# A change to a kernel

A Trainium2 kernel in Tile for eight cores. Each change is traced through the code before it is run; then its result is given, and at the end why.

## The inputs

From the reference program:

~~~python
kernel_name = 'mk_sandwich_d1_jaxref_r8_2d8a92'
~~~

The reference program's inputs, by name, type and shape, before any split over the cores:

~~~text
L0_attn_x: bfloat16 [2, 1024, 128]
L0_attn_w_in: bfloat16 [384, 128]
L0_attn_kernel_offsets: bfloat16 [16, 16]
L0_attn_kernel_amplitudes: bfloat16 [16, 16]
L0_attn_kernel_sharpness: bfloat16 [16, 16]
L0_ffn_ln1_w: bfloat16 [128]
L0_ffn_ln1_b: bfloat16 [128]
L0_ffn_w_qkv: bfloat16 [128, 384]
L0_ffn_w_proj: bfloat16 [128, 128]
L0_ffn_ln2_w: bfloat16 [128]
L0_ffn_ln2_b: bfloat16 [128]
L0_ffn_gate_w: bfloat16 [128, 8]
L0_ffn_gate_b: bfloat16 [8]
L0_ffn_w1: bfloat16 [8, 128, 512]
L0_ffn_w2: bfloat16 [8, 512, 128]
~~~

## The kernel

This version passes the check below.

~~~python
import numpy as np
import ml_dtypes
import concourse.bass as bass
from concourse import mybir
from contextlib import ExitStack
F32 = mybir.dt.float32
BF = mybir.dt.bfloat16
U32 = mybir.dt.uint32
ACT = mybir.ActivationFunctionType
ALU = mybir.AluOpType
H, L, B = 16, 1024, 2
EPS = 1e-5
SC = 1.0 / np.sqrt(8.0)
NE, HID = 8, 512
NREL = 1152
WLEN = 136
THRESH = 2048
GROUPS = [list(range(8))]
def input_shard_spec():
    return {}
def _bf_table():
    t = np.zeros((128, 128 + 128), np.float32)
    t[:, 0:128] = np.eye(128)
    t[:, 128:256] = np.eye(128)[::-1]
    return t.astype(ml_dtypes.bfloat16)
def _f32_table():
    t = np.zeros((128, 128 + 8 + 8 + 2 + 16), np.float32)
    p = np.arange(128)
    t[:, 0:128] = np.eye(128)
    t[p, 128 + p // 16] = 1.0
    t[:, 136:144] = np.arange(8)[None, :]
    t[p, 146 + p // 8] = 1.0
    t[:, 144] = (p // 8) % 2 == 0
    t[:, 145] = (p // 8) % 2 == 1
    return t
def kernel(tc, ins, outs):
    nc = tc.nc
    ins = {k: v[tuple(slice(None) for _ in v.shape)] for k, v in ins.items()}
    x = ins["L0_attn_x"]
    out = outs[0]
    with ExitStack() as es:
        const = es.enter_context(tc.tile_pool(name="const", bufs=1))
        esw = es.enter_context(ExitStack())
        sm = esw.enter_context(tc.tile_pool(name="sm", bufs=3))
        wk = esw.enter_context(tc.tile_pool(name="wk", bufs=2))
        esp = es.enter_context(ExitStack())
        dr = es.enter_context(tc.tile_pool(name="dr", bufs=1, space=bass.MemoryType.DRAM))
        psO = esp.enter_context(tc.tile_pool(name="psO", bufs=2, space=bass.MemoryType.PSUM))
        psM = esp.enter_context(tc.tile_pool(name="psM", bufs=2, space=bass.MemoryType.PSUM))
        ess = es.enter_context(ExitStack())
        pp = ess.enter_context(tc.tile_pool(name="pp", bufs=16))
        psS = ess.enter_context(tc.tile_pool(name="psS", bufs=2, space=bass.MemoryType.PSUM))
        psT = []
        es.enter_context(tc.manual_schedule(engines={mybir.EngineType.PE, mybir.EngineType.Activation, mybir.EngineType.DVE}))
        pid_sp = nc.sync.partition_id()
        pid_act = nc.scalar.partition_id()
        pid_pool = nc.gpsimd.partition_id()
        xa0 = const.tile([128, 8, 128], BF, name="xa0")
        xq = [const.tile([128, 128], BF, name=f"xq{b}") for b in range(B)]
        xk1 = const.tile([128, 128], BF, name="xk1")
        ctab = const.tile([128, 256], BF, name="ctab")
        ftab = const.tile([128, 162], F32, name="ftab")
        win = const.tile([128, 3, 128], BF, name="win")
        kp3 = const.tile([128, 3, 2], BF, name="kp3")
        wqkv = const.tile([128, 384], BF, name="wqkv")
        wproj = const.tile([128, 128], BF, name="wproj")
        gw = const.tile([128, 8], BF, name="gw")
        w1 = const.tile([128, NE, HID], BF, name="w1")
        w2 = const.tile([128, 4, NE, 128], BF, name="w2")
        ln1 = const.tile([128, 2], BF, name="ln1")
        ln2 = const.tile([128, 2], BF, name="ln2")
        ln2w = const.tile([128, 128], BF, name="ln2w")
        ln2b = const.tile([128, 128], BF, name="ln2b")
        gb = const.tile([128, 8], BF, name="gb")
        btab = nc.inline_tensor(_bf_table(), name="btabd")
        ftabd = nc.inline_tensor(_f32_table(), name="ftabd")
        def load_kp(i, n):
            with nc.allow_non_contiguous_dma(reason="tiny"):
                nc.sync.dma_start(out=kp3[:, i, :], in_=ins[f"L0_attn_kernel_{n}"].flatten().rearrange("(g p) -> p g", p=128))
        load_kp(0, "offsets")
        load_kp(1, "sharpness")
        nc.scalar.dma_start(out=xq[0][:], in_=x[0, bass.ds(pid_act * 128, 128), :])
        nc.sync.dma_start(out=xa0[:], in_=x[0].rearrange("(p k) d -> p k d", k=8))
        nc.sync.dma_start(out=ctab[:], in_=btab[:, :])
        nc.sync.dma_start(out=win[:], in_=ins["L0_attn_w_in"].rearrange("(t e) d -> e t d", e=128))
        load_kp(2, "amplitudes")
        nc.sync.dma_start(out=ftab[:], in_=ftabd[:, :])
        nc.sync.dma_start(out=xq[1][:], in_=x[1, bass.ds(pid_sp * 128, 128), :])
        nc.sync.dma_start(out=xk1[:], in_=x[1].rearrange("(p k) d -> p k d", k=8)[:, bass.ds(pid_sp, 1), :].rearrange("p o d -> p (o d)"))
        def load_rest():
            nc.sync.dma_start(out=wqkv[:], in_=ins["L0_ffn_w_qkv"])
            with nc.allow_non_contiguous_dma(reason="tiny"):
                nc.sync.dma_start(out=ln1[:, 0:1], in_=ins["L0_ffn_ln1_w"].unsqueeze(1))
                nc.sync.dma_start(out=ln1[:, 1:2], in_=ins["L0_ffn_ln1_b"].unsqueeze(1))
                nc.sync.dma_start(out=ln2[:, 0:1], in_=ins["L0_ffn_ln2_w"].unsqueeze(1))
                nc.sync.dma_start(out=ln2[:, 1:2], in_=ins["L0_ffn_ln2_b"].unsqueeze(1))
            nc.sync.dma_start(out=wproj[:], in_=ins["L0_ffn_w_proj"])
            nc.sync.dma_start(out=gw[:], in_=ins["L0_ffn_gate_w"])
            nc.sync.dma_start(out=ln2w[:], in_=ins["L0_ffn_ln2_w"].unsqueeze(0).to_broadcast([128, 128]))
            nc.sync.dma_start(out=ln2b[:], in_=ins["L0_ffn_ln2_b"].unsqueeze(0).to_broadcast([128, 128]))
            nc.sync.dma_start(out=gb[:], in_=ins["L0_ffn_gate_b"].unsqueeze(0).to_broadcast([128, 8]))
        def load_moe():
            nc.sync.dma_start(out=w1[:], in_=ins["L0_ffn_w1"].rearrange("e d h -> d e h"))
            for e in range(NE):
                nc.sync.dma_start(out=w2[:, :, e, :], in_=ins["L0_ffn_w2"][e].rearrange("(c p) d -> p c d", p=128))
        ident = ctab[:, 0:128]
        rev = ctab[:, 128:256]
        identf = ftab[:, 0:128]
        m8 = ftab[:, 128:136]
        iota8 = ftab[:, 136:144]
        hmask = ftab[:, 146:162]
        hm = ftab[:, 144:146]
        m16 = ftab[:, 128:136]
        nhalf = const.tile([128, 8], F32, name="nhalf")
        nc.gpsimd.memset(nhalf[:], -0.5)
        base8 = const.tile([128, 8], F32, name="base8")
        nc.gpsimd.iota(base8[:], pattern=[[128, 8]], base=-1023, channel_multiplier=0, allow_small_or_imprecise_dtypes=True)
        mybase = const.tile([128, 1], F32, name="mybase")
        nc.gpsimd.tensor_copy(mybase[:], base8[:, bass.ds(pid_pool, 1)])
        nfi = const.tile([128, NREL], F32, name="nfi")
        nc.gpsimd.iota(nfi[:], pattern=[[1, NREL]], base=0, channel_multiplier=0, allow_small_or_imprecise_dtypes=True)
        warm = const.tile([128, 640], BF, name="warm")
        nc.vector.memset(warm[:], 0.0)
        warm1 = const.tile([128, 128], BF, name="warm1")
        nc.vector.memset(warm1[:], 1.0)
        def warm_pe(ps, n):
            for _ in range(n):
                nc.tensor.matmul(ps[:].rearrange("p a q -> p (a q)")[:, 0:512], warm[:, 0:128], warm[:, 128:640], start=True, stop=True)
        def rsq(out_ap, ve_ap):
            nc.gpsimd.tensor_tensor(out=out_ap, in0=ve_ap, in1=nhalf[:, 0:ve_ap.shape[1]], op=ALU.pow)
        def stats(src, tag, scale=None):
            st = sm.tile([128, 6], F32, name="st" + tag, tag="st" + tag)
            nc.vector.bn_stats(out=st[:], in_=src)
            mv = sm.tile([128, 2], F32, name="mv" + tag, tag="mv" + tag)
            nc.vector.bn_aggr(out=mv[:], in_=st[:])
            return mv
        nb = const.tile([128, 2], F32, name="nb")
        nsh = const.tile([128, 2], F32, name="nsh")
        ampf = const.tile([128, 2], F32, name="ampf")
        A = const.tile([128, 2, 8], BF, name="A")
        G = const.tile([128, 2, NREL], BF, name="G")
        nc.vector.tensor_scalar(out=nb[:], in0=kp3[:, 0, :], scalar1=-1.0, scalar2=mybase[:], op0=ALU.mult, op1=ALU.add)
        nc.vector.scalar_tensor_tensor(out=nsh[:], in0=kp3[:, 1, :], scalar=-1.0, in1=kp3[:, 1, :], op0=ALU.mult, op1=ALU.min)
        for g in range(2):
            sq = wk.tile([128, NREL], F32, name="sq")
            nc.scalar.activation(sq[:], nfi[:], ACT.Square, bias=nb[:, g:g + 1])
            nc.scalar.activation(G[:, g, :], sq[:], ACT.Exp, scale=nsh[:, g:g + 1])
        W = const.tile([128, 8, WLEN, 2], BF, name="W")
        E = const.tile([128, 8, 9, 2], BF, name="E")
        def bias_mm():
            bp = psM.tile([128, 9, 16], F32, name="bp", tag="m")
            Gv = G[:].rearrange("p g (n c) -> p g n c", c=9)
            for g in range(2):
                for c in range(9):
                    nc.tensor.matmul(bp[:, c, 8 * g:8 * g + 8], Gv[:, g, :, c], A[:, g, :], start=True, stop=True)
            return bp
        def bias_tail(bp):
            nc.scalar.activation(E[:].rearrange("p a c b -> p c a b"), bp[:].rearrange("p c (a b) -> p c a b", b=2), ACT.Exp)
            Ed = dr.tile([8, NREL, 2], BF, name="Ed")
            with nc.allow_non_contiguous_dma(reason="36 byte rows"):
                nc.sync.dma_start(out=Ed[:].rearrange("a (p c) b -> p a (c b)", c=9), in_=E[:].rearrange("p a c b -> p a (c b)"))
            src = Ed[:]
            ap = bass.AP(tensor=src.tensor, offset=src.offset, ap=[[16, 128], [2 * NREL, 8], [1, 2 * WLEN]])
            nc.sync.dma_start(out=W[:].rearrange("p a m b -> p a (m b)"), in_=ap)
        def make_qbd(qT_ps, tag):
            q2 = wk.tile([128, 128, 2], BF, name="q2")
            nc.vector.tensor_tensor(out=q2[:], in0=qT_ps.unsqueeze(2).to_broadcast([128, 128, 2]), in1=hm.unsqueeze(1).to_broadcast([128, 128, 2]), op=ALU.mult)
            q = const.tile([128, 8, 256], BF, name="qbd" + tag)
            q2f = q2[:].rearrange("p q b -> p (q b)")
            def part(lo, hi):
                for a in range(lo, hi):
                    nc.vector.tensor_scalar(out=q[:, a, :], in0=q2f, scalar1=m8[:, a:a + 1], scalar2=None, op0=ALU.mult)
            return q, part
        wT = const.tile([128, 3, 128], BF, name="wT")
        def ln_pre(srcs):
            n = len(srcs)
            st = wk.tile([128, 6, 6], F32, name="pst", bufs=4)
            mv = wk.tile([128, 6, 2], F32, name="pmv", bufs=4)
            for k in range(n):
                nc.vector.bn_stats(out=st[:, k, :], in_=srcs[k])
            for k in range(n):
                nc.vector.bn_aggr(out=mv[:, k, :], in_=st[:, k, :])
            rs = wk.tile([128, 6], F32, name="prs", bufs=4)
            ve = wk.tile([128, 6], F32, name="pve", bufs=4)
            nc.vector.tensor_scalar_add(ve[:, 0:n], mv[:, 0:n, 1], EPS)
            rsq(rs[:, 0:n], ve[:, 0:n])
            return mv, rs
        def ln_apply(srcs, mv, rs, engs):
            xn = wk.tile([128, 3, 128], BF, name="xn", bufs=3)
            for k in range(len(srcs)):
                engs[k].tensor_scalar(out=xn[:, k, :], in0=srcs[k], scalar1=mv[:, k, 0:1], scalar2=rs[:, k:k + 1], op0=ALU.subtract, op1=ALU.mult)
            return xn
        def ln_T(xn, mats):
            n = len(mats)
            tpx = psM.tile([128, 3, 128], BF, name="tpx", tag="m")
            xT = wk.tile([128, 3, 128], BF, name="xT", bufs=3)
            for k in range(n):
                nc.tensor.transpose(tpx[:, k, :], xn[:, k, :], mats[k])
            nc.vector.tensor_copy(xT[:, 0:n, :], tpx[:, 0:n, :])
            return xT
        KT0 = const.tile([128, 8, 128], BF, name="KT0")
        Vx0 = const.tile([128, 8, H, 9], BF, name="Vx0")
        nc.gpsimd.memset(Vx0[:, :, :, 8:9], 1.0)
        pay = []
        for i in range(3):
            t = const.tile([128, 272], BF, name=f"pay{i}")
            nc.gpsimd.memset(t[:, 128:272].rearrange("p (h d) -> p h d", d=9)[:, :, 8:9], 1.0)
            pay.append(t)
        ev = [const.tile([128, 8, 272], BF, name=f"ev{i}") for i in range(3)]
        def kv0_mm(xT, i0, n):
            kv = psM.tile([128, 4, 128], F32, name="kv", tag="m")
            nc.tensor.matmul(kv[:, 0:n, :], wT[:, 0, :], xT[:, i0:i0 + n, :], start=True, stop=True)
            for j in range(n):
                nc.tensor.matmul(kv[:, 2 + j, :], xT[:, i0 + j, :], wT[:, 1, :], start=True, stop=True)
            return kv
        def kv0_k(kv, k0, n):
            nc.vector.tensor_copy(KT0[:, k0:k0 + n, :], kv[:, 0:n, :])
        def kv0_v(kv, k0, n):
            nc.vector.tensor_copy(Vx0[:, k0:k0 + n, :, 0:8], kv[:, 2:2 + n, :].rearrange("p k (h d) -> p k h d", d=8))
        def prep_pair(g, mv, rs, engs):
            xn = ln_apply([xa0[:, 2 * g, :], xa0[:, 2 * g + 1, :]], mv, rs, engs)
            yield
            if g > 1:
                yield
            xT = ln_T(xn, [rev, rev])
            yield
            kv = kv0_mm(xT, 0, 2)
            kv0_k(kv, 2 * g, 2)
            kv0_v(kv, 2 * g, 2)
            yield
        def kvq_pay(i, kT_lhs, kT_rhs, v_lhs, v_rhs, q_lhs, q_rhs, tag):
            kv = psM.tile([128, 3, 128], F32, name="kvq", tag="m")
            nc.tensor.matmul(kv[:, 0, :], kT_lhs, kT_rhs, start=True, stop=True)
            nc.tensor.matmul(kv[:, 1, :], v_lhs, v_rhs, start=True, stop=True)
            nc.tensor.matmul(kv[:, 2, :], q_lhs, q_rhs, start=True, stop=True)
            nc.vector.tensor_copy(pay[i][:, 0:128], kv[:, 0, :])
            nc.vector.tensor_copy(pay[i][:, 128:272].rearrange("p (h d) -> p h d", d=9)[:, :, 0:8], kv[:, 1, :].rearrange("p (h d) -> p h d", d=8))
            with tc.collective(replica_groups=GROUPS, shared_outs=[ev[i][:]], sems=1) as cc:
                (recv,) = cc.sems
                inc = cc.remote_dma_broadcast_einops(ev[i][:], pay[i][:], remote_sem=recv, repeat="R p f -> S p R f")
                cc.wait_inc(recv, inc, acquire=[ev[i][:]])
            return make_qbd(kv[:, 2, :], tag)
        qbds = {}
        def prep_b1(mv, rs):
            xn = ln_apply([xq[1][:], xk1[:]], mv, rs, [nc.vector, nc.vector])
            yield
            xT = ln_T(xn, [ident, rev])
            yield
            q, part = kvq_pay(0, wT[:, 0, :], xT[:, 1, :], xT[:, 1, :], wT[:, 1, :], wT[:, 2, :], xT[:, 0, :], "11")
            yield
            part(0, 4)
            yield
            part(4, 8)
            qbds[1] = q
            yield
        o_t, s_t, p_t = {}, {}, {}
        def kt_of(i):
            a, kt = i // 16, (i % 16) // 2
            return KT0[:, kt, :] if a == 0 else ev[a - 1][:, kt, 0:128]
        def v_of(i):
            a, kt = i // 16, (i % 16) // 2
            return Vx0[:, kt, :, :] if a == 0 else ev[a - 1][:, kt, 128:272].rearrange("p (h d) -> p h d", d=9)
        def qk_exp(i):
            half = i % 2
            s = psS.tile([128, 4, 256], F32, name="s", tag="s")
            q = qbds[i // 16]
            for gg in range(2):
                c = 4 * half + 2 * gg
                nc.tensor.matmul(s[:, 2 * gg:2 * gg + 2, :], kt_of(i), q[:, c:c + 2, :], start=True, stop=True)
            p = pp.tile([128, 4, 128, 2], BF, name="p", tag="p")
            nc.scalar.activation(p[:].rearrange("p a q b -> p a (q b)"), s[:], ACT.Exp, scale=float(SC))
            p_t[i] = p
        def mult(i, eng=None):
            half, kt = i % 2, (i % 16) // 2
            sh = 7 - kt
            (eng or nc.vector).tensor_tensor(out=p_t[i][:], in0=p_t[i][:], in1=W[:, 4 * half:4 * half + 4, sh:sh + 128, :], op=ALU.mult)
        def av(i):
            a, half = i // 16, i % 2
            if i % 16 == 0:
                o_t[a] = psO.tile([128, H, 9], F32, name="o", tag="o")
            p = p_t.pop(i)
            for hh in range(8):
                h = 8 * half + hh
                nc.tensor.matmul(
                    o_t[a][:, h, :], p[:, hh // 2, :, hh % 2], v_of(i)[:, h, :],
                    start=(i % 16 == 0 and hh == 0), stop=(i % 16 == 15 and hh == 7), skip_group_check=True,
                )
        flags = const.tile([128, 2, 208], F32, name="flags")
        def in_range(src_ap, c0, lo, hi):
            n = src_ap.shape[1]
            nc.gpsimd.tensor_scalar(out=flags[:, 0, c0:c0 + n], in0=src_ap, scalar1=lo, scalar2=None, op0=ALU.is_ge)
            nc.gpsimd.tensor_scalar(out=flags[:, 1, c0:c0 + n], in0=src_ap, scalar1=hi, scalar2=None, op0=ALU.is_le)
        def normalize(a, dt):
            o = o_t[a]
            li = const.tile([128, H], F32, name=f"li{a}")
            nc.vector.reciprocal(li[:], o[:, :, 8])
            in_range(li[:], 16 * a, 1e-30, 1e10)
            att = wk.tile([128, 128], dt, name=f"att{a}")
            nc.vector.tensor_tensor(
                out=att[:].rearrange("p (h d) -> p h d", d=8), in0=o[:, :, 0:8],
                in1=li[:].unsqueeze(2).to_broadcast([128, H, 8]), op=ALU.mult,
            )
            return att
        x1s, us = [], []
        ln1f = const.tile([128, 2], F32, name="ln1f")
        def post1(b):
            att = normalize(b, F32)
            yield
            mv = stats(att[:], "a")
            ve = sm.tile([128, 1], F32, name="vea")
            nc.vector.tensor_scalar_add(ve[:], mv[:, 1:2], EPS)
            r = sm.tile([128, 1], F32, name="ra")
            rsq(r[:], ve[:])
            yield
            yield
            z = const.tile([128, 128], F32, name=f"z{b}")
            nc.vector.scalar_tensor_tensor(out=z[:], in0=att[:], scalar=r[:], in1=xq[b][:], op0=ALU.mult, op1=ALU.add)
            mz = stats(z[:], "b")
            ve2 = sm.tile([128, 2], F32, name="veb")
            nc.vector.tensor_scalar(out=ve2[:, 0:1], in0=mz[:, 1:2], scalar1=1.0 + EPS, scalar2=EPS * EPS, op0=ALU.mult, op1=ALU.add)
            nc.vector.tensor_scalar_add(ve2[:, 1:2], mz[:, 1:2], EPS)
            r12 = const.tile([128, 2], F32, name=f"rb{b}")
            rsq(r12[:], ve2[:])
            yield
            yield
            xh = wk.tile([128, 128], BF, name="xh")
            nc.vector.tensor_scalar(out=xh[:], in0=z[:], scalar1=mz[:, 0:1], scalar2=r12[:, 0:1], op0=ALU.subtract, op1=ALU.mult)
            mr = sm.tile([128, 1], F32, name="mr")
            nc.gpsimd.tensor_tensor(out=mr[:], in0=mv[:, 0:1], in1=r[:], op=ALU.mult)
            x1 = const.tile([128, 128], F32, name=f"x1_{b}")
            nc.gpsimd.tensor_scalar(out=x1[:], in0=z[:], scalar1=mr[:], scalar2=None, op0=ALU.subtract)
            u = const.tile([128, 128], F32, name=f"u_{b}")
            nc.gpsimd.tensor_scalar(out=u[:], in0=z[:], scalar1=mz[:, 0:1], scalar2=r12[:, 1:2], op0=ALU.subtract, op1=ALU.mult)
            x1s.append(x1)
            us.append(u)
            yield
            tpu = psM.tile([128, 128], BF, name="tpu", tag="m")
            nc.tensor.transpose(tpu[:], xh[:], ident)
            xnT = wk.tile([128, 128], BF, name="xnT")
            nc.vector.tensor_scalar(out=xnT[:], in0=tpu[:], scalar1=ln1f[:, 0:1], scalar2=ln1f[:, 1:2], op0=ALU.mult, op1=ALU.add)
            yield
            q, part = kvq_pay(1 + b, wqkv[:, 128:256], xnT[:], xnT[:], wqkv[:, 256:384], wqkv[:, 0:128], xnT[:], f"2{b}")
            yield
            part(0, 4)
            yield
            part(4, 8)
            qbds[2 + b] = q
            yield
        gwc = const.tile([128, 8], F32, name="gwc")
        gbias = const.tile([128, 8], F32, name="gbias")
        def gate_consts():
            ln2f = const.tile([128, 2], F32, name="ln2f")
            nc.vector.tensor_copy(ln2f[:], ln2[:])
            gws = wk.tile([128, 8], F32, name="gws")
            nc.vector.tensor_scalar(out=gws[:], in0=gw[:], scalar1=ln2f[:, 0:1], scalar2=None, op0=ALU.mult)
            mean1 = const.tile([128, 128], F32, name="mean1")
            nc.vector.memset(mean1[:], 1.0 / 128)
            bcol = wk.tile([128, 128], F32, name="bcol")
            nc.vector.tensor_copy(bcol[:], ln2f[:, 1:2].to_broadcast([128, 128]))
            gwf = wk.tile([128, 8], F32, name="gwf")
            nc.vector.tensor_copy(gwf[:], gw[:])
            yield
            yield
            cp = psM.tile([128, 2, 8], F32, name="cp", tag="m")
            nc.tensor.matmul(cp[:, 0, :], mean1[:], gws[:], start=True, stop=True)
            nc.tensor.matmul(cp[:, 1, :], bcol[:], gwf[:], start=True, stop=True)
            nc.vector.tensor_tensor(out=gwc[:], in0=gws[:], in1=cp[:, 0, :], op=ALU.subtract)
            nc.vector.tensor_tensor(out=gbias[:], in0=gb[:], in1=cp[:, 1, :], op=ALU.add)
            yield
        def gate_part(b, last, T):
            att = normalize(2 + b, BF)
            yield
            tpy = psM.tile([128, 128], BF, name="tpy", tag="m")
            nc.tensor.transpose(tpy[:], att[:], ident)
            yT = wk.tile([128, 128], BF, name="yT")
            nc.vector.tensor_copy(yT[:], tpy[:])
            yield
            pj = psM.tile([128, 128], F32, name="pj", tag="m")
            nc.tensor.matmul(pj[:], yT[:], wproj[:], start=True, stop=True)
            x2 = const.tile([128, 128], F32, name=f"x2_{b}")
            nc.vector.tensor_tensor(out=x2[:], in0=pj[:], in1=us[b][:], op=ALU.add)
            mv = stats(x2[:], "d")
            ve = sm.tile([128, 1], F32, name="ved")
            nc.vector.tensor_scalar_add(ve[:], mv[:, 1:2], EPS)
            r = sm.tile([128, 1], F32, name="rd")
            rsq(r[:], ve[:])
            yield
            tpf = psM.tile([128, 128], F32, name="tpf", tag="m")
            nc.tensor.transpose(tpf[:], x2[:], identf)
            xfT = wk.tile([128, 128], F32, name="xfT")
            if last:
                nc.scalar.copy(xfT[:], tpf[:])
            else:
                nc.vector.tensor_copy(xfT[:], tpf[:])
            yield
            lg = psM.tile([128, 8], F32, name="lg", tag="m")
            nc.tensor.matmul(lg[:], xfT[:], gwc[:], start=True, stop=True)
            xf = wk.tile([128, 128], F32, name="xf")
            lgs = wk.tile([128, 8], F32, name="lgs")
            nc.vector.scalar_tensor_tensor(out=lgs[:], in0=lg[:], scalar=r[:], in1=gbias[:], op0=ALU.mult, op1=ALU.add)
            mx = wk.tile([128, 8], F32, name="mx")
            nc.vector.max(out=mx[:], in_=lgs[:])
            nc.vector.tensor_scalar(out=xf[:], in0=x2[:], scalar1=mv[:, 0:1], scalar2=r[:], op0=ALU.subtract, op1=ALU.mult)
            ix = wk.tile([128, 8], U32, name="ix")
            nc.vector.max_index(out=ix[:], in_max=mx[:], in_values=lgs[:])
            nc.vector.tensor_tensor(out=xf[:], in0=xf[:], in1=ln2w[:], op=ALU.mult)
            oh = const.tile([128, 8], F32, name=f"oh{b}")
            nc.vector.tensor_tensor(out=oh[:], in0=iota8, in1=ix[:, 0:1].to_broadcast([128, 8]), op=ALU.is_equal)
            xfb = wk.tile([128, 128], BF, name="xfb")
            nc.vector.tensor_tensor(out=xfb[:], in0=xf[:], in1=ln2b[:], op=ALU.add)
            yield
            dg = const.tile([128, 8, 128], BF, name=f"dg{b}")
            for e in range(8):
                if last and e % 3 == 2:
                    nc.scalar.activation(dg[:, e, :], ident, ACT.Copy, scale=oh[:, e:e + 1])
                elif last and e == 7:
                    nc.gpsimd.tensor_scalar(out=dg[:, e, :], in0=ident, scalar1=oh[:, e:e + 1], scalar2=None, op0=ALU.mult)
                else:
                    nc.vector.tensor_scalar(out=dg[:, e, :], in0=ident, scalar1=oh[:, e:e + 1], scalar2=None, op0=ALU.mult)
                if e == 3 and not last:
                    yield
            yield
            if last:
                nc.vector.tensor_reduce(out=fmin[:], in_=flags[:], op=ALU.min, axis=mybir.AxisListType.XY)
            xm = [const.tile([128, 4, 128], BF, name=f"xm{b}_{c}") for c in range(2)]
            for c in range(2):
                xmp = (psT[0].tile([128, 4, 128], F32, name="xmp", tag="t") if last else psM.tile([128, 4, 128], F32, name="xmp", tag="m"))
                nc.tensor.matmul(xmp[:], xfb[:], dg[:, 4 * c:4 * c + 4, :], start=True, stop=True)
                if last and c == 1:
                    nc.scalar.copy(xm[c][:], xmp[:])
                else:
                    nc.vector.tensor_copy(xm[c][:], xmp[:])
                if not last:
                    yield
            T.update(x2=x2, xm=xm, dg=dg, oh=oh)
            yield
        def moe_part(b, T):
            x2, xm, dg = T["x2"], T["xm"], T["dg"]
            hT = []
            for g in range(2):
                hp = psT[0].tile([128, 2, 2, 128], F32, name="hp", tag="t")
                for c in range(2):
                    for e in range(8):
                        nc.tensor.matmul(hp[:, 0, c, :], w1[:, e, 128 * (2 * g + c):128 * (2 * g + c) + 128], xm[e // 4][:, e % 4, :], start=(e == 0), stop=(e == 7))
                    if c == 1:
                        h = wk.tile([128, 2, 128], BF, name=f"hT{g}")
                        nc.scalar.activation(h[:], hp[:, 0, :, :], ACT.Gelu_apprx_tanh)
                        hT.append(h)
                    yield
            yp = [psT[0].tile([128, 4, 128], F32, name=f"yp{i}", tag="t") for i in range(2)]
            ym = []
            for g in range(2):
                for half in range(2):
                    for c in range(2):
                        nc.tensor.matmul(yp[half][:], hT[g][:, c, :], w2[:, 2 * g + c, 4 * half:4 * half + 4, :], start=(g == 0 and c == 0), stop=(g == 1 and c == 1))
                    if g == 1:
                        for k in range(2):
                            t = wk.tile([128, 2, 128], BF, name=f"ym{half}{k}")
                            if b == 1 and k == 1:
                                nc.vector.tensor_copy(t[:], yp[half][:, 2 * k:2 * k + 2, :])
                            else:
                                nc.scalar.copy(t[:], yp[half][:, 2 * k:2 * k + 2, :])
                            ym.append(t)
                    yield
            if b == 1:
                fps = psM.tile([128, 16], F32, name="fps", tag="m")
                nc.tensor.matmul(fps[:], warm1[:], good[0][:, :, 128:130], start=True, stop=True)
                nc.vector.tensor_reduce(out=fsum[:], in_=fps[:], op=ALU.add, axis=mybir.AxisListType.X)
                nc.vector.tensor_copy(fint[:], fsum[:])
            ys = psM.tile([128, 128], F32, name="ys", tag="m")
            for e in range(8):
                nc.tensor.matmul(ys[:], dg[:, e, :], ym[e // 2][:, e % 2, :], start=(e == 0), stop=(e == 7))
            x3 = wk.tile([128, 128], F32, name="x3")
            nc.vector.tensor_tensor(out=x3[:], in0=ys[:], in1=x2[:], op=ALU.add)
            mv = stats(x3[:], "e")
            ve = sm.tile([128, 1], F32, name="vee")
            nc.vector.tensor_scalar_add(ve[:], mv[:, 1:2], EPS)
            r = sm.tile([128, 1], F32, name="re")
            rsq(r[:], ve[:])
            yield
            nc.vector.tensor_scalar(out=x3[:], in0=x3[:], scalar1=mv[:, 0:1], scalar2=r[:], op0=ALU.subtract, op1=ALU.mult)
            w = 130 if b == 0 else 128
            ob = const.tile([128, w], BF, name=f"ob{b}")
            nc.vector.tensor_tensor(out=ob[:, 0:128], in0=x3[:], in1=x1s[b][:], op=ALU.add)
            if b == 0:
                nc.vector.tensor_copy(ob[:, 128:130], fmin[:].to_broadcast([128, 2]))
            og = const.tile([128, 8, w], BF, name=f"og{b}")
            with tc.collective(replica_groups=GROUPS, shared_outs=[og[:]], sems=1) as cc:
                (recv,) = cc.sems
                inc = cc.remote_dma_broadcast_einops(og[:], ob[:], remote_sem=recv, repeat="R (a b) f -> S (R a) b f", sizes={"b": 8})
                cc.wait_inc(recv, inc, acquire=[og[:]])
            nc.sync.dma_start(out=out[b].rearrange("(p k) d -> p k d", k=8), in_=og[:, :, 0:128])
            good.append(og)
            yield
        def fallback():
            with ExitStack() as fs:
                fb = fs.enter_context(tc.tile_pool(name="fb", bufs=1))
                fw = fs.enter_context(tc.tile_pool(name="fw", bufs=1))
                fd = fs.enter_context(tc.tile_pool(name="fd", bufs=1, space=bass.MemoryType.DRAM))
                fp = fs.enter_context(tc.tile_pool(name="fp", bufs=2, space=bass.MemoryType.PSUM))
                fl = fs.enter_context(tc.tile_pool(name="fl", bufs=1, space=bass.MemoryType.PSUM))
                xf_ = x.rearrange("b l d -> (b l) d")
                of_ = out[:, :, :].rearrange("b l d -> (b l) d")
                QT = fb.tile([128, 2048], BF, name="fQT")
                KT = fb.tile([128, 2048], BF, name="fKT")
                V = fb.tile([128, 16, 128], BF, name="fV")
                QM = fb.tile([128, 2048], BF, name="fQM")
                AT = fb.tile([128, 16, 128], F32, name="fAT")
                X1 = fb.tile([128, 16, 128], F32, name="fX1")
                U = fb.tile([128, 16, 128], F32, name="fU")
                BW = fb.tile([128, 1920], F32, name="fBW")
                revf = fb.tile([128, 128], F32, name="frev")
                nc.vector.tensor_copy(revf[:], rev)
                par = fb.tile([16, 3, 16], BF, name="fpar")
                for i, n in enumerate(("offsets", "sharpness", "amplitudes")):
                    nc.gpsimd.dma_start(out=par[:, i, :], in_=ins[f"L0_attn_kernel_{n}"])
                pf = fb.tile([16, 3, 16], F32, name="fpf")
                nc.vector.tensor_scalar(out=pf[:, 0, :], in0=par[:, 0, :], scalar1=-1.0, scalar2=None, op0=ALU.mult)
                nc.vector.scalar_tensor_tensor(out=pf[:, 1, :], in0=par[:, 1, :], scalar=-1.0, in1=par[:, 1, :], op0=ALU.mult, op1=ALU.min)
                nc.vector.tensor_copy(pf[:, 2, :], par[:, 2, :])
                rel = fb.tile([16, 1024], F32, name="frel")
                prof = fb.tile([16, 1024], F32, name="fprof")
                ex = fb.tile([16, 1024], F32, name="fex")
                pd = fd.tile([16, 2048], F32, name="fpd")
                for half in range(2):
                    nc.gpsimd.iota(rel[:], pattern=[[-1, 1024]], base=1023 - 1024 * half, channel_multiplier=0, allow_small_or_imprecise_dtypes=True)
                    nc.vector.memset(prof[:], 0.0)
                    with tc.For_i(0, 16, 1) as k:
                        nc.scalar.activation(ex[:], rel[:], ACT.Square, bias=pf[:, 0, bass.ds(k, 1)])
                        nc.scalar.activation(ex[:], ex[:], ACT.Exp, scale=pf[:, 1, bass.ds(k, 1)])
                        nc.vector.scalar_tensor_tensor(out=prof[:], in0=ex[:], scalar=pf[:, 2, bass.ds(k, 1)], in1=prof[:], op0=ALU.mult, op1=ALU.add)
                    nc.gpsimd.dma_start(out=pd[:, 1024 * half:1024 * half + 1024], in_=prof[:])
                wd = fd.tile([16, 128, 1920], F32, name="fwd")
                src = pd[:]
                nc.gpsimd.dma_start(out=wd[:], in_=bass.AP(tensor=src.tensor, offset=src.offset, ap=[[2048, 16], [1, 128], [1, 1920]]))
                def f_ln(src_ap):
                    st = fw.tile([128, 6], F32, name="fst")
                    nc.vector.bn_stats(out=st[:], in_=src_ap)
                    mv = fw.tile([128, 2], F32, name="fmv")
                    nc.vector.bn_aggr(out=mv[:], in_=st[:])
                    ve = fw.tile([128, 1], F32, name="fve")
                    nc.vector.tensor_scalar_add(ve[:], mv[:, 1:2], EPS)
                    r = fw.tile([128, 1], F32, name="fr")
                    nc.gpsimd.tensor_tensor(out=r[:], in0=ve[:], in1=nhalf[:, 0:1], op=ALU.pow)
                    return mv, r
                def f_apply(dst, src_ap, mv, r):
                    nc.vector.tensor_scalar(out=dst, in0=src_ap, scalar1=mv[:, 0:1], scalar2=r[:], op0=ALU.subtract, op1=ALU.mult)
                def f_qkv(t, xT, xTq, wk_, wv_, wq_):
                    kv = fp.tile([128, 3, 128], F32, name="fkv", tag="fa")
                    nc.tensor.matmul(kv[:, 0, :], wk_, xT, start=True, stop=True)
                    nc.tensor.matmul(kv[:, 1, :], xT, wv_, start=True, stop=True)
                    nc.tensor.matmul(kv[:, 2, :], wq_, xTq, start=True, stop=True)
                    nc.vector.tensor_copy(KT[:, bass.ds(t * 128, 128)], kv[:, 0, :])
                    nc.vector.tensor_copy(V[:, bass.ds(t, 1), :], kv[:, 1:2, :])
                    nc.vector.tensor_copy(QT[:, bass.ds(t * 128, 128)], kv[:, 2, :])
                def f_attention(biased):
                    with tc.For_i(0, 16, 1) as h:
                        if biased:
                            nc.gpsimd.dma_start(out=BW[:], in_=wd[bass.ds(h, 1), :, :].rearrange("o c m -> (o c) m"))
                        nc.vector.tensor_scalar(out=QM[:], in0=QT[:], scalar1=hmask[:, bass.ds(h, 1)], scalar2=None, op0=ALU.mult)
                        for b in range(2):
                            with tc.For_i(0, 8, 1) as tq:
                                S = fl.tile([128, 1024], F32, name="fS", tag="fS")
                                for j in range(2):
                                    nc.tensor.matmul(S[:, 512 * j:512 * j + 512], QM[:, bass.ds(tq * 128 + b * 1024, 128)], KT[:, b * 1024 + 512 * j:b * 1024 + 512 * j + 512], start=True, stop=True)
                                lo = fw.tile([128, 1024], F32, name="flo")
                                if biased:
                                    nc.vector.scalar_tensor_tensor(out=lo[:], in0=S[:], scalar=float(SC), in1=BW[:, bass.ds(tq * (-128) + 896, 1024)], op0=ALU.mult, op1=ALU.add)
                                else:
                                    nc.vector.tensor_scalar(out=lo[:], in0=S[:], scalar1=float(SC), scalar2=None, op0=ALU.mult)
                                mx = fw.tile([128, 1], F32, name="fmx")
                                nc.vector.tensor_reduce(out=mx[:], in_=lo[:], op=ALU.max, axis=mybir.AxisListType.X)
                                nmx = fw.tile([128, 1], F32, name="fnmx")
                                nc.vector.tensor_scalar(out=nmx[:], in0=mx[:], scalar1=-1.0, scalar2=None, op0=ALU.mult)
                                P = fw.tile([128, 1024], BF, name="fP")
                                nc.scalar.activation(P[:], lo[:], ACT.Exp, bias=nmx[:])
                                l = fw.tile([128, 1], F32, name="fl_")
                                nc.vector.tensor_reduce(out=l[:], in_=P[:], op=ALU.add, axis=mybir.AxisListType.X)
                                il = fw.tile([128, 1], F32, name="fil")
                                nc.vector.reciprocal(il[:], l[:])
                                pt = fp.tile([128, 8, 128], BF, name="fpt", tag="fb")
                                for kt in range(8):
                                    nc.tensor.transpose(pt[:, kt, :], P[:, 128 * kt:128 * kt + 128], ident)
                                PT = fw.tile([128, 8, 128], BF, name="fPT")
                                nc.vector.tensor_copy(PT[:], pt[:])
                                o = fp.tile([128, 8], F32, name="fo", tag="fa")
                                for kt in range(8):
                                    nc.tensor.matmul(o[:], PT[:, kt, :], V[:, b * 8 + kt, bass.ds(h * 8, 8)], start=(kt == 0), stop=(kt == 7))
                                nc.vector.tensor_scalar(out=AT[:, bass.ds(tq + b * 8, 1), bass.ds(h * 8, 8)], in0=o[:].unsqueeze(1), scalar1=il[:], scalar2=None, op0=ALU.mult)
                with tc.For_i(0, 16, 1) as t:
                    xt = fw.tile([128, 128], BF, name="fxt")
                    nc.gpsimd.dma_start(out=xt[:], in_=xf_[bass.ds(t * 128, 128), :])
                    mv, r = f_ln(xt[:])
                    xn = fw.tile([128, 128], BF, name="fxn")
                    f_apply(xn[:], xt[:], mv, r)
                    tt = fp.tile([128, 2, 128], BF, name="ftt", tag="fb")
                    nc.tensor.transpose(tt[:, 0, :], xn[:], ident)
                    nc.tensor.transpose(tt[:, 1, :], xn[:], rev)
                    xT = fw.tile([128, 2, 128], BF, name="fxT")
                    nc.vector.tensor_copy(xT[:], tt[:])
                    f_qkv(t, xT[:, 0, :], xT[:, 1, :], wT[:, 0, :], wT[:, 1, :], wT[:, 2, :])
                f_attention(True)
                with tc.For_i(0, 16, 1) as t:
                    xt = fw.tile([128, 128], BF, name="fxt")
                    nc.gpsimd.dma_start(out=xt[:], in_=xf_[bass.ds(t * 128, 128), :])
                    ar = fp.tile([128, 128], F32, name="far", tag="fa")
                    nc.tensor.matmul(ar[:], revf[:], AT[:, bass.ds(t, 1), :].rearrange("p o d -> p (o d)"), start=True, stop=True)
                    at = fw.tile([128, 128], F32, name="fat")
                    nc.vector.tensor_copy(at[:], ar[:])
                    mv, r = f_ln(at[:])
                    x1 = fw.tile([128, 128], F32, name="fx1")
                    f_apply(x1[:], at[:], mv, r)
                    nc.vector.tensor_tensor(out=x1[:], in0=x1[:], in1=xt[:], op=ALU.add)
                    nc.vector.tensor_copy(X1[:, bass.ds(t, 1), :], x1[:].unsqueeze(1))
                    mv, r = f_ln(x1[:])
                    u = fw.tile([128, 128], F32, name="fu")
                    f_apply(u[:], x1[:], mv, r)
                    nc.vector.tensor_copy(U[:, bass.ds(t, 1), :], u[:].unsqueeze(1))
                    mv, r = f_ln(u[:])
                    xn = fw.tile([128, 128], BF, name="fxn")
                    f_apply(xn[:], u[:], mv, r)
                    tt = fp.tile([128, 128], BF, name="ftt2", tag="fb")
                    nc.tensor.transpose(tt[:], xn[:], ident)
                    xT = fw.tile([128, 128], BF, name="fxT2")
                    nc.vector.tensor_scalar(out=xT[:], in0=tt[:], scalar1=ln1f[:, 0:1], scalar2=ln1f[:, 1:2], op0=ALU.mult, op1=ALU.add)
                    f_qkv(t, xT[:], xT[:], wqkv[:, 128:256], wqkv[:, 256:384], wqkv[:, 0:128])
                f_attention(False)
                with tc.For_i(0, 16, 1) as t:
                    yb = fw.tile([128, 128], BF, name="fyb")
                    nc.vector.tensor_copy(yb[:], AT[:, bass.ds(t, 1), :].rearrange("p o d -> p (o d)"))
                    tt = fp.tile([128, 128], BF, name="fty", tag="fb")
                    nc.tensor.transpose(tt[:], yb[:], ident)
                    yT = fw.tile([128, 128], BF, name="fyT")
                    nc.vector.tensor_copy(yT[:], tt[:])
                    pj = fp.tile([128, 128], F32, name="fpj", tag="fa")
                    nc.tensor.matmul(pj[:], yT[:], wproj[:], start=True, stop=True)
                    x2 = fw.tile([128, 128], F32, name="fx2")
                    nc.vector.tensor_tensor(out=x2[:], in0=pj[:], in1=U[:, bass.ds(t, 1), :].rearrange("p o d -> p (o d)"), op=ALU.add)
                    mv, r = f_ln(x2[:])
                    tf = fp.tile([128, 128], F32, name="ftf", tag="fa")
                    nc.tensor.transpose(tf[:], x2[:], identf)
                    xfT = fw.tile([128, 128], F32, name="fxfT")
                    nc.vector.tensor_copy(xfT[:], tf[:])
                    lg = fp.tile([128, 8], F32, name="flg", tag="fa")
                    nc.tensor.matmul(lg[:], xfT[:], gwc[:], start=True, stop=True)
                    lgs = fw.tile([128, 8], F32, name="flgs")
                    nc.vector.scalar_tensor_tensor(out=lgs[:], in0=lg[:], scalar=r[:], in1=gbias[:], op0=ALU.mult, op1=ALU.add)
                    m8x = fw.tile([128, 8], F32, name="fm8")
                    nc.vector.max(out=m8x[:], in_=lgs[:])
                    ix = fw.tile([128, 8], U32, name="fix")
                    nc.vector.max_index(out=ix[:], in_max=m8x[:], in_values=lgs[:])
                    oh = fw.tile([128, 8], F32, name="foh")
                    nc.vector.tensor_tensor(out=oh[:], in0=iota8, in1=ix[:, 0:1].to_broadcast([128, 8]), op=ALU.is_equal)
                    xf = fw.tile([128, 128], F32, name="fxf")
                    f_apply(xf[:], x2[:], mv, r)
                    nc.vector.tensor_tensor(out=xf[:], in0=xf[:], in1=ln2w[:], op=ALU.mult)
                    xfb = fw.tile([128, 128], BF, name="fxfb")
                    nc.vector.tensor_tensor(out=xfb[:], in0=xf[:], in1=ln2b[:], op=ALU.add)
                    dg = fw.tile([128, 8, 128], BF, name="fdg")
                    nc.vector.tensor_tensor(out=dg[:], in0=ident.unsqueeze(1).to_broadcast([128, 8, 128]), in1=oh[:].unsqueeze(2).to_broadcast([128, 8, 128]), op=ALU.mult)
                    xm = fw.tile([128, 8, 128], BF, name="fxm")
                    for c in range(2):
                        xp = fp.tile([128, 4, 128], F32, name="fxp", tag="fa")
                        nc.tensor.matmul(xp[:], xfb[:], dg[:, 4 * c:4 * c + 4, :], start=True, stop=True)
                        nc.vector.tensor_copy(xm[:, 4 * c:4 * c + 4, :], xp[:])
                    hT = fw.tile([128, 4, 128], BF, name="fhT")
                    for c in range(4):
                        hp = fp.tile([128, 128], F32, name="fhp", tag="fa")
                        for e in range(8):
                            nc.tensor.matmul(hp[:], w1[:, e, 128 * c:128 * c + 128], xm[:, e, :], start=(e == 0), stop=(e == 7))
                        nc.scalar.activation(hT[:, c, :], hp[:], ACT.Gelu_apprx_tanh)
                    ym = fw.tile([128, 8, 128], BF, name="fym")
                    for half in range(2):
                        yp = fp.tile([128, 4, 128], F32, name="fyp", tag="fa")
                        for c in range(4):
                            nc.tensor.matmul(yp[:], hT[:, c, :], w2[:, c, 4 * half:4 * half + 4, :], start=(c == 0), stop=(c == 3))
                        nc.vector.tensor_copy(ym[:, 4 * half:4 * half + 4, :], yp[:])
                    ys = fp.tile([128, 128], F32, name="fys", tag="fa")
                    for e in range(8):
                        nc.tensor.matmul(ys[:], dg[:, e, :], ym[:, e, :], start=(e == 0), stop=(e == 7))
                    x3 = fw.tile([128, 128], F32, name="fx3")
                    nc.vector.tensor_tensor(out=x3[:], in0=ys[:], in1=x2[:], op=ALU.add)
                    mv, r = f_ln(x3[:])
                    f_apply(x3[:], x3[:], mv, r)
                    ob = fw.tile([128, 128], BF, name="fob")
                    nc.vector.tensor_tensor(out=ob[:], in0=x3[:], in1=X1[:, bass.ds(t, 1), :].rearrange("p o d -> p (o d)"), op=ALU.add)
                    nc.gpsimd.dma_start(out=of_[bass.ds(t * 128, 128), :], in_=ob[:])
        lq = ln_pre([xq[0][:]])
        lk = ln_pre([xa0[:, 0, :], xa0[:, 1, :]])
        l1 = ln_pre([xa0[:, 2, :], xa0[:, 3, :]])
        nc.vector.tensor_copy(ampf[:], kp3[:, 2, :])
        for g in range(2):
            nc.vector.tensor_scalar(out=A[:, g, :], in0=m16, scalar1=ampf[:, g:g + 1], scalar2=None, op0=ALU.mult)
        wps = psS.tile([128, 4, 256], F32, name="wps", tag="s")
        warm_pe(wps, 10)
        tp = psM.tile([128, 3, 128], BF, name="tp", tag="m")
        for i in range(3):
            nc.tensor.transpose(tp[:, i, :], win[:, i, :], ident)
        warm_pe(wps, 3)
        xnq = ln_apply([xq[0][:]], *lq, [nc.vector])
        nc.vector.tensor_copy(wT[:], tp[:])
        xTq = ln_T(xnq, [ident])
        warm_pe(wps, 1)
        xnk = ln_apply([xa0[:, 0, :], xa0[:, 1, :]], *lk, [nc.vector] * 2)
        qp = psM.tile([128, 128], F32, name="qp", tag="m")
        nc.tensor.matmul(qp[:], wT[:, 2, :], xTq[:, 0, :], start=True, stop=True)
        xTk = ln_T(xnk, [rev, rev])
        warm_pe(wps, 2)
        q, part = make_qbd(qp[:], "10")
        kv = kv0_mm(xTk, 0, 2)
        bp = bias_mm()
        warm_pe(wps, 2)
        part(0, 2)
        kv0_k(kv, 0, 2)
        part(2, 4)
        bias_tail(bp)
        load_rest()
        qbds[0] = q
        L23 = [None, None]
        def later(i):
            if i == 0:
                part(4, 8)
                L23[:] = ln_pre([xa0[:, k, :] for k in range(4, 8)] + [xq[1][:], xk1[:]])
            if i == 1:
                kv0_v(kv, 0, 2)
            if i == 4:
                nc.vector.tensor_copy(ln1f[:], ln1[:])
            if i == 10:
                load_moe()
            if i == 40:
                in_range(E[:].rearrange("p a c b -> p (a c b)"), 64, 1e-12, 1e15)
        mults = {8: [0, -1, 2], 9: [3, -4, 5], 10: [6, 8], 11: [-7, 9], 12: [11], 13: [-10, 12], 14: [13], 15: [14], 16: [15]}
        avs = {9: [0], 11: [1, 2], 12: [3], 13: [4, 5], 14: [6], 16: [7, 8], 17: [9], 18: [10, 11], 19: [12, 13], 20: [14, 15], 21: [16, 17], 22: [18], 23: [19]}
        for i in range(18, 34):
            mults[i] = [i - 2]
        mults[17] = []
        mults[18] = [16]
        for i in range(24, 35):
            avs[i] = [i - 4] if i < 34 else [30, 31]
        starts = {2: lambda: prep_pair(2, L23[0][:, 0:2, :], L23[1][:, 0:2], [nc.gpsimd] * 2), 4: lambda: prep_pair(3, L23[0][:, 2:4, :], L23[1][:, 2:4], [nc.gpsimd] * 2), 7: lambda: prep_b1(L23[0][:, 4:6, :], L23[1][:, 4:6]), 38: gate_consts, 21: lambda: post1(0), 35: lambda: post1(1)}
        gens = [prep_pair(1, *l1, [nc.vector] * 2)]
        for i in range(64):
            qk_exp(i)
            later(i)
            for j in mults.get(i, []):
                mult(abs(j), nc.gpsimd if j < 0 else None)
            for j in avs.get(i, []):
                av(j)
            if i >= 34:
                av(i - 2)
            if i in starts:
                gens.append(starts[i]())
            if i == 51:
                T0 = {}
                gens.append(gate_part(0, False, T0))
            for g in list(gens):
                try:
                    next(g)
                except StopIteration:
                    gens.remove(g)
        av(62)
        av(63)
        for g in gens:
            for _ in g:
                pass
        ess.close()
        psT.append(esp.enter_context(tc.tile_pool(name="psT", bufs=4, space=bass.MemoryType.PSUM)))
        T1 = {}
        good = []
        fmin = const.tile([128, 1], F32, name="fmin")
        fsum = const.tile([128, 1], F32, name="fsum")
        fint = const.tile([128, 1], mybir.dt.int32, name="fint")
        ga = gate_part(1, True, T1)
        ma = moe_part(0, T0)
        next(ma)
        for _ in ga:
            next(ma, None)
        mb = moe_part(1, T1)
        for _ in range(4):
            next(mb)
            next(ma, None)
        for _ in ma:
            pass
        for _ in mb:
            pass
        esp.close()
        esw.close()
        val = nc.values_load(fint[0:1, 0:1], min_val=0, max_val=2048)
        with tc.If(val < THRESH, preferred_fallthrough_block=False):
            fallback()
~~~

## The check

Each version is built for the chip and then run in the instruction-level simulator with its race detector on. The run must end, and the outputs must be finite and agree with the reference within bounds. A version can fail by a data race, a semaphore race, a deadlock, NaN or inf, wrong values, a read of memory that it has not written, or a refusal by the build. The simulator fills memory that was never written with NaN and refuses most reads of bytes that still belong to an earlier tile. Tile gives a tile its slot at its first write; tiles of one tag take their slots in the order in which the code first writes them, while other ready work may be reordered; a deadlock over slots is found when the kernel is built. The race detector takes semaphore waits and drains, with what follows from them, as order. Queue order serves between TensorE's matmuls and transposes, except in the row-tile case below; on another engine it does not order a compute instruction's write after an earlier compute instruction's read, whatever the distance. It also counts as data races, when nothing orders them, two engines on one PSUM bank and 32-partition quadrant, reads included; two matmuls from different row tiles of one tiling mode into one bank and quadrant; and two Pool instructions in which different Q7 cores both read or both write the same 16 partitions, the cores being counted from each operand's start partition. A wait on an engine's compute instruction covers its earlier compute instructions. Most reads of SBUF or PSUM bytes last written under another tensor's name are refused, padding included.

## Change 1, to the kernel above

~~~diff
--- before.py
+++ after.py
@@ -51,8 +51,7 @@
         pp = ess.enter_context(tc.tile_pool(name="pp", bufs=16))
         psS = ess.enter_context(tc.tile_pool(name="psS", bufs=2, space=bass.MemoryType.PSUM))
         psT = []
-        es.enter_context(tc.manual_schedule(engines={mybir.EngineType.PE, mybir.EngineType.Activation, mybir.EngineType.DVE}))
-        pid_sp = nc.sync.partition_id()
+        es.enter_context(tc.manual_schedule(engines={mybir.EngineType.PE, mybir.EngineType.Activation, mybir.EngineType.DVE, mybir.EngineType.SP}))
         pid_act = nc.scalar.partition_id()
         pid_pool = nc.gpsimd.partition_id()
         xa0 = const.tile([128, 8, 128], BF, name="xa0")
@@ -85,6 +84,7 @@
         nc.sync.dma_start(out=win[:], in_=ins["L0_attn_w_in"].rearrange("(t e) d -> e t d", e=128))
         load_kp(2, "amplitudes")
         nc.sync.dma_start(out=ftab[:], in_=ftabd[:, :])
+        pid_sp = nc.sync.partition_id()
         nc.sync.dma_start(out=xq[1][:], in_=x[1, bass.ds(pid_sp * 128, 128), :])
         nc.sync.dma_start(out=xk1[:], in_=x[1].rearrange("(p k) d -> p k d", k=8)[:, bass.ds(pid_sp, 1), :].rearrange("p o d -> p (o d)"))
         def load_rest():
@@ -148,7 +148,7 @@
         W = const.tile([128, 8, WLEN, 2], BF, name="W")
         E = const.tile([128, 8, 9, 2], BF, name="E")
         def bias_mm():
-            bp = psM.tile([128, 9, 16], F32, name="bp", tag="m")
+            bp = psO.tile([128, 9, 16], F32, name="bp", tag="o")
             Gv = G[:].rearrange("p g (n c) -> p g n c", c=9)
             for g in range(2):
                 for c in range(9):
@@ -687,42 +687,42 @@
                     nc.gpsimd.dma_start(out=of_[bass.ds(t * 128, 128), :], in_=ob[:])
         lq = ln_pre([xq[0][:]])
         lk = ln_pre([xa0[:, 0, :], xa0[:, 1, :]])
-        l1 = ln_pre([xa0[:, 2, :], xa0[:, 3, :]])
-        nc.vector.tensor_copy(ampf[:], kp3[:, 2, :])
-        for g in range(2):
-            nc.vector.tensor_scalar(out=A[:, g, :], in0=m16, scalar1=ampf[:, g:g + 1], scalar2=None, op0=ALU.mult)
         wps = psS.tile([128, 4, 256], F32, name="wps", tag="s")
         warm_pe(wps, 10)
         tp = psM.tile([128, 3, 128], BF, name="tp", tag="m")
         for i in range(3):
             nc.tensor.transpose(tp[:, i, :], win[:, i, :], ident)
-        warm_pe(wps, 3)
         xnq = ln_apply([xq[0][:]], *lq, [nc.vector])
         nc.vector.tensor_copy(wT[:], tp[:])
+        warm_pe(wps, 1)
         xTq = ln_T(xnq, [ident])
         warm_pe(wps, 1)
         xnk = ln_apply([xa0[:, 0, :], xa0[:, 1, :]], *lk, [nc.vector] * 2)
         qp = psM.tile([128, 128], F32, name="qp", tag="m")
         nc.tensor.matmul(qp[:], wT[:, 2, :], xTq[:, 0, :], start=True, stop=True)
+        q, part = make_qbd(qp[:], "10")
+        warm_pe(wps, 1)
         xTk = ln_T(xnk, [rev, rev])
-        warm_pe(wps, 2)
-        q, part = make_qbd(qp[:], "10")
+        warm_pe(wps, 1)
         kv = kv0_mm(xTk, 0, 2)
-        bp = bias_mm()
-        warm_pe(wps, 2)
+        warm_pe(wps, 1)
         part(0, 2)
         kv0_k(kv, 0, 2)
         part(2, 4)
-        bias_tail(bp)
+        qbds[0] = q
+        qk_exp(0)
+        part(4, 8)
+        l1 = ln_pre([xa0[:, 2, :], xa0[:, 3, :]])
+        nc.vector.tensor_copy(ampf[:], kp3[:, 2, :])
+        for g in range(2):
+            nc.vector.tensor_scalar(out=A[:, g, :], in0=m16, scalar1=ampf[:, g:g + 1], scalar2=None, op0=ALU.mult)
+        kv0_v(kv, 0, 2)
+        bias_tail(bias_mm())
         load_rest()
-        qbds[0] = q
         L23 = [None, None]
         def later(i):
             if i == 0:
-                part(4, 8)
                 L23[:] = ln_pre([xa0[:, k, :] for k in range(4, 8)] + [xq[1][:], xk1[:]])
-            if i == 1:
-                kv0_v(kv, 0, 2)
             if i == 4:
                 nc.vector.tensor_copy(ln1f[:], ln1[:])
             if i == 10:
@@ -740,7 +740,8 @@
         starts = {2: lambda: prep_pair(2, L23[0][:, 0:2, :], L23[1][:, 0:2], [nc.gpsimd] * 2), 4: lambda: prep_pair(3, L23[0][:, 2:4, :], L23[1][:, 2:4], [nc.gpsimd] * 2), 7: lambda: prep_b1(L23[0][:, 4:6, :], L23[1][:, 4:6]), 38: gate_consts, 21: lambda: post1(0), 35: lambda: post1(1)}
         gens = [prep_pair(1, *l1, [nc.vector] * 2)]
         for i in range(64):
-            qk_exp(i)
+            if i:
+                qk_exp(i)
             later(i)
             for j in mults.get(i, []):
                 mult(abs(j), nc.gpsimd if j < 0 else None)
~~~

### Trace

1. The diff, in order.
   - Hunk 1 adds SP to `manual_schedule` and removes the early `pid_sp`.
   - Hunk 2 reads `pid_sp` after the `ftab` load, before the `xq[1]` and `xk1` loads.
   - Hunk 3 moves `bp` from `psM` tag "m" to `psO` tag "o".
   - Hunk 4 reorders the prologue: `l1`, `ampf` and `A` go later; the warm-up counts change; `make_qbd` precedes the second `ln_T`; `qk_exp(0)`, `part(4, 8)` and `kv0_v` come before the loop, and `bias_tail(bias_mm())` after them.
   - Hunk 5 skips `qk_exp(0)` inside the loop with `if i:`.

2. `pid_sp` is used in the two DMAs directly below its new line and nowhere else; `pid_act` and `pid_pool` stay. In SP program order the register is filled before `bass.ds(pid_sp * 128, 128)` needs it. Closed.

3. Can SP in written order form a cycle with PE, ACT and DVE, which also run in written order? SP's DMAs are: input loads with no on-chip producer; the `Ed` store, which needs `E`; the `W` load, which needs `Ed`; `load_rest`; `load_moe` at i=10; the final output stores. The `E` exponential needs `bias_mm`, which needs `A` (DVE, written earlier) and `G` (ACT, written earlier). DVE's copy `ln1f` at i=4 needs `ln1`, which sits on SP behind `W`. Every one of these producers is written before its consumer. Four queues that follow one common written order, with only backward dependencies, cannot wait in a circle; Pool remains free to reorder. Closed for the local work.

4. Could the collectives break that? No printed line places their signals on an engine. What is printed shows `pay[i]` written before the collective, `ev[i]` read after it, and all eight cores running the same text. If some part sits on SP, then the entries before it are the loads and the `Ed`/`W` pair, none of which depends on a later collective. For b=0 the store of `og` precedes the b=1 collective, and it needs only the b=0 arrival, which every core sends without needing b=1. No cycle appears.

5. Does losing free scheduling on SP lose a data order? `W` is read from `Ed` through a hand-built access pattern. The Trainium skill's DMA page states that two DMAs on one queue are not ordered, and that the reader must wait for the first one's completion semaphore. The lines are the same `dma_start` pair on `Ed` tile handles as before, and `src.tensor` is still `Ed`'s own tensor. Manual scheduling fixes the place in the queue; the semaphores still come from tracked accesses, as they already do for PE, ACT and DVE. Closed.

6. `bp` in `psO`: [128, 9, 16] F32 is 576 bytes, one bank, smaller than or equal to `o` (16·9·4 = 576). PSUM total: `psO` 2 banks, `psM` 2, `psS` 2 × 4 KiB = 4 banks, together 8. No growth. Slots of tag "o": `bp` 0, `o_t[0]` 1 (i=9), `o_t[1]` 0 (i=21, `avs[21]` holds 16), `o_t[2]` 1 (`av(32)` at i=34), `o_t[3]` 0 (`av(48)` at i=50). `o_t[1]` needs `bp` free: its sole reader is the ACT exponential in `bias_tail`, before the loop. `o_t[2]` needs `normalize(0)`, whose `post1(0)` starts at i=21. `o_t[3]` needs `normalize(1)`, from `post1(1)` at i=35. All releases are written earlier.

7. Do written-bits left by `bp` in slot 0 spoil `o_t[1]`, where only the first of its matmuls has `start`? The last `bp` matmul leaves bits set in its 8 columns. The Trainium skill's PSUM page says a `first_mm` matmul clears the bits of the whole bank over the quadrants it writes; `av(16)`, hh=0, writes 128 partitions, so all four quadrants are cleared. Later heads find clear bits and overwrite, then accumulate. Within `bp` each matmul has `start=True` and its own 8 columns, and clearing bits leaves data alone. Closed.

8. Tag "m", 2 slots: `tp` 0, `tpx`(q) 1, `qp` 0, `tpx`(k) 1, `kv` 0, then `prep_pair(1)`'s `tpx` 1. `qp` needs the `wT` copy, written before. `tpx`(k) needs the first `xT` copy. `kv` needs `qp` read by `make_qbd`; that read on DVE now precedes the `xTk` copy, so it is earlier still. The next slot-0 user, `prep_pair(1)`'s `kv`, needs `kv0_v`, now before the loop. Order holds.

9. Tag "s": `wps` 0, `s` for i=0 1, for i=1 0. The last `warm_pe(wps, 1)` precedes `part(0, 2)`, so `wps` frees before i=1. Nothing reads `wps`. `s` for i=2 needs the i=0 exponential on ACT, already written.

10. `qk_exp(0)`: half 0, c = 0 and 2, reads `q[:, 0:4, :]`. `part(0, 2)` and `part(2, 4)` write exactly those; `KT0[:, 0, :]` comes from `kv0_k(kv, 0, 2)`. All precede it. i=1 reads `q[:, 4:8, :]`, written by `part(4, 8)`, before the loop. `part(4, 8)` beside the PE read of 0:4 touches different bytes. `p_t[0]` is set once; `mult(0)` at i=8 finds it. `if i:` gives i=0 no second run, and i=63 runs as before.

11. Moved statistics: `pst`, `pmv`, `prs`, `pve` have 4 buffers, used in order `lq`, `lk`, `l1`, `L23`: four allocations, no reuse. `xn` and `xT` have 3 slots and keep their order. `l1` is bound before `gens`; `A` is written before `bias_mm`. `kv0_v` fills columns 0:8 of `Vx0`, Pool's memset column 8; first read at `av(0)`, i=9.

12. Does the removal of `part(4, 8)` and `kv0_v` from `later` leave a user without data? Both now run once outside; the `part` inside `prep_b1` and `post1` is a local name. `W` is first needed by `mult(0)` at i=8, after `bias_tail`. No operand is of a new kind for its engine.

13. Every place closes. The riskiest new access is `o_t[1]` taking `bp`'s bank, closed by the ACT read in `bias_tail` and `start=(i % 16 == 0 and hh == 0)`. A residue of doubt lies with SP under manual order around the collectives. The forecast is a pass.

Verdict before the run: it passes the check (chance of passing: 86 in 100).

### Result

The version passed the check.

## Why change 1 passed

A near version read memory that it had not written, or went out of bounds:

~~~text
concourse.bass_interp.WorkerFailure: Worker process crashed during simulation: 1 (exit code 1), 2 (exit code 1), 3 (exit code 1), 4 (exit code 1), 5 (exit code 1), 6 (exit code 1), 7 (exit code 1), 8 (exit code 1)
Worker 1 raised RuntimeError: Attempt to read data for sbuf tensor A_168 (id: 33) accessed memory that's uninitialized
(The other workers' errors are in this exception's `raised`, and on stderr.)
~~~

From that version to this one:

~~~diff
--- before.py
+++ after.py
@@ -52,6 +52,5 @@
         psS = ess.enter_context(tc.tile_pool(name="psS", bufs=2, space=bass.MemoryType.PSUM))
         psT = []
-        es.enter_context(tc.manual_schedule(engines={mybir.EngineType.PE, mybir.EngineType.Activation, mybir.EngineType.DVE}))
-        pid_sp = nc.sync.partition_id()
+        es.enter_context(tc.manual_schedule(engines={mybir.EngineType.PE, mybir.EngineType.Activation, mybir.EngineType.DVE, mybir.EngineType.SP}))
         pid_act = nc.scalar.partition_id()
         pid_pool = nc.gpsimd.partition_id()
@@ -86,4 +85,5 @@
         load_kp(2, "amplitudes")
         nc.sync.dma_start(out=ftab[:], in_=ftabd[:, :])
+        pid_sp = nc.sync.partition_id()
         nc.sync.dma_start(out=xq[1][:], in_=x[1, bass.ds(pid_sp * 128, 128), :])
         nc.sync.dma_start(out=xk1[:], in_=x[1].rearrange("(p k) d -> p k d", k=8)[:, bass.ds(pid_sp, 1), :].rearrange("p o d -> p (o d)"))
@@ -712,5 +712,4 @@
         qbds[0] = q
         qk_exp(0)
-        bp = bias_mm()
         part(4, 8)
         l1 = ln_pre([xa0[:, 2, :], xa0[:, 3, :]])
@@ -719,5 +718,5 @@
             nc.vector.tensor_scalar(out=A[:, g, :], in0=m16, scalar1=ampf[:, g:g + 1], scalar2=None, op0=ALU.mult)
         kv0_v(kv, 0, 2)
-        bias_tail(bp)
+        bias_tail(bias_mm())
         load_rest()
         L23 = [None, None]
~~~

The riskiest point is the moved `A`. In the passing code its writes stood well above `bp = bias_mm()`; the change puts the loop `nc.vector.tensor_scalar(out=A[:, g, :], ...)` after `qk_exp(0)` and `part(4, 8)`. What keeps it right is that the matmuls which read `A[:, g, :]` are traced only by `bias_tail(bias_mm())`, below that loop.

The near version shows what this placement prevents. It called `bp = bias_mm()` directly after `qk_exp(0)`, ahead of `part(4, 8)` and of the loop that fills `A`. Tile takes dependencies from the access history in written order, so those matmuls had no earlier writer of `A` to wait for. The message names the tensor: "sbuf tensor A_168 ... accessed memory that's uninitialized". The rule comes from the dependency tracking and the message, not from a chip limit.

The near diff also differs in SP scheduling and in the place of `pid_sp`, but neither writes `A`.

The second risk, `bp` in `psO`, also holds: 2 + 2 + 4 banks give 8, the one ACT read of `bp` precedes the loop, and `av(16)` opens the reused slot with a `start` matmul that clears the bank's bits in all four quadrants.

The trace in hindsight. The forecast was right. Step 3 decided it ("`A` (DVE, written earlier)"), and step 11 repeats the point: "`A` is written before `bias_mm`". Both give it in a clause.

Step 8 is true at "that read on DVE now precedes the `xTk` copy, so it is earlier still": before the change `make_qbd` stood after `ln_T(xnk, [rev, rev])`, though already ahead of `kv0_mm`; the slot order 0, 1, 0, 1, 0 is right.

Step 4 left open where collective work is issued; `cc.wait_inc` by default executes nothing and holds no engine, and the pass settles the doubt about SP for the simulator. The chip: not run.

To carry over. When a prologue is reordered under a written-order schedule, find for each moved consumer the line that fills its operand and check that it is still written above the call, as with `A` and `bias_mm()`.
